# A change to a kernel

A Trainium2 kernel in Tile for eight cores. Each change is traced through the code before it is run; then its result is given, and at the end why.

## The inputs

From the reference program:

~~~python
kernel_name = 'mk_macaron_d1_jaxref_r8_7b21a2'
_drawn_inputs = setup_float32
def setup_float32(seed: int=0):
    np.random.seed(seed)
    _w = jnp.asarray
    def _L0_attn_setup():
        import jax, jax.numpy as jnp
        import numpy as np
        HIDDEN = 256
        N_HEADS = 16
        N_KV_HEADS = 4
        HEAD_DIM = 128
        THETA = 10000.0
        MASK_NEG = -2.3819763e+38
        def apply_rotary_emb(x, theta=THETA):
            B, S, H, D = x.shape
            half = D // 2
            freqs = 1.0 / theta ** (jnp.arange(0, D, 2, dtype=jnp.float32) / D)
            ang = jnp.arange(S, dtype=jnp.float32)[:, None] * freqs[None, :]
            cos = jnp.cos(ang)[None, :, None, :]
            sin = jnp.sin(ang)[None, :, None, :]
            xf = x.astype(jnp.float32)
            x1, x2 = (xf[..., :half], xf[..., half:])
            real = x1 * cos - x2 * sin
            imag = x1 * sin + x2 * cos
            return jnp.concatenate([real, imag], axis=-1).astype(x.dtype)
        key = jax.random.key(0)
        k1, k2, k3 = jax.random.split(key, 3)
        B, S = (2, 256)
        lim_qkv = 1.0 / np.sqrt(HIDDEN)
        lim_o = 1.0 / np.sqrt(N_HEADS * HEAD_DIM)
        x = jax.random.normal(k1, (B, S, HIDDEN), dtype=jnp.float32)
        Wqkv = jax.random.uniform(k2, (HIDDEN, (N_HEADS + 2 * N_KV_HEADS) * HEAD_DIM), minval=-lim_qkv, maxval=lim_qkv, dtype=jnp.float32)
        Wo = jax.random.uniform(k3, (N_HEADS * HEAD_DIM, HIDDEN), minval=-lim_o, maxval=lim_o, dtype=jnp.float32)
        return {'x': x, 'Wqkv': Wqkv, 'Wo': Wo}
    _L0_attn_in = _L0_attn_setup()
    def _L0_ffn_setup():
        import jax, jax.numpy as jnp
        import numpy as np
        B, T, D, F, E, K = (2, 128, 256, 96, 16, 2)
        key = jax.random.key(0)
        k0, k1, k2, k3, k4 = jax.random.split(key, 5)
        scale = 0.02
        return {'x': jax.random.normal(k0, (B, T, D), dtype=jnp.float32), 'router_w': jax.random.normal(k1, (D, E), dtype=jnp.float32) * scale, 'gate_w': jax.random.normal(k2, (E, D, F), dtype=jnp.float32) * scale, 'up_w': jax.random.normal(k3, (E, D, F), dtype=jnp.float32) * scale, 'down_w': jax.random.normal(k4, (E, F, D), dtype=jnp.float32) * scale}
    _L0_ffn_in = _L0_ffn_setup()
    _d = {'L0_attn_x': _L0_attn_in['x'], 'L0_attn_Wqkv': _L0_attn_in['Wqkv'], 'L0_attn_Wo': _L0_attn_in['Wo'], 'L0_ffn_router_w': _L0_ffn_in['router_w'], 'L0_ffn_gate_w': _L0_ffn_in['gate_w'], 'L0_ffn_up_w': _L0_ffn_in['up_w'], 'L0_ffn_down_w': _L0_ffn_in['down_w']}
    _x0 = _d['L0_attn_x']
    _d['L0_attn_x'] = jax.random.normal(jax.random.fold_in(jax.random.key(0), 1), (4, 512, 256), dtype=_x0.dtype)
    del _x0
    return _d
def setup_float32(seed=0):
    import zlib
    import numpy as np
    out = dict(_drawn_inputs(seed))
    spreads = {}
    factors = {'L0_ffn_router_w': 8.0,
     'L0_ffn_gate_w': 7.789,
     'L0_ffn_up_w': 7.719,
     'L0_ffn_down_w': 7.69}
    for name, (base, spread) in spreads.items():
        noise = np.random.default_rng([zlib.crc32(name.encode()), seed]).standard_normal(out[name].shape)
        drawn = base * np.exp(spread * noise) if base else spread * noise
        out[name] = jnp.asarray(drawn.astype(out[name].dtype))
    for name, factor in factors.items():
        out[name] = (out[name] * factor).astype(out[name].dtype)
    return out
def setup_inputs():
    return {k: jnp.asarray(v).astype(jnp.bfloat16) for k, v in setup_float32(0).items()}
~~~

## The kernel

This version passes the check below.

~~~python
import numpy as np
import ml_dtypes
from concourse import mybir, bass
from concourse.libnrt import PhysicalAddress
import concourse.replica_groups as rg
dt = mybir.dt
A = mybir.ActivationFunctionType
OP = mybir.AluOpType
F32, F16, BF = dt.float32, dt.float16, dt.bfloat16
PSUM = bass.MemoryType.PSUM
ENG = mybir.EngineType
def input_shard_spec():
    return {"L0_attn_x": (("core_a", "core_b"), None, None)}
def _tables():
    half = 64
    fr = 1.0 / 10000.0 ** (np.arange(0, 128, 2, dtype=np.float64) / 128)
    cs = np.zeros((2, 128, 2, 256), np.float32)
    bias = np.zeros((2, 128, 2), np.float32)
    for h in range(2):
        pos = np.concatenate([h * 128 + np.arange(128), (3 - h) * 128 + np.arange(128)])
        ang = (pos[None, :].astype(np.float32) * fr[:, None].astype(np.float32)).astype(np.float64)
        c, s = np.cos(ang), np.sin(ang)
        cs[h, :half, 0] = c
        cs[h, half:, 0] = c
        cs[h, :half, 1] = -s
        cs[h, half:, 1] = s
        bias[h, :, 0] = 0.0 if h == 1 else -1e30
        bias[h, :, 1] = 0.0 if h == 0 else -1e30
    msk = np.zeros((2, 128, 2, 4, 128), np.float32)
    for h in range(2):
        blk = (h, 3 - h, 1 - h, 2 + h)
        for t in range(2):
            qp = blk[t] * 128 + np.arange(128)
            for i in range(4):
                kp = blk[i] * 128 + np.arange(128)
                msk[h, :, t, i] = np.where(kp[None, :] <= qp[:, None], 0.0, -1e30)
    sel = np.zeros((16, 4, 128), np.float32)
    for j in range(4):
        for p in range(128):
            e = 4 * j + p // 32
            sel[e, j, p] = 0.25
    perm = np.zeros((128, 128), np.float32)
    for d in range(128):
        perm[(d + 64) % 128, d] = 1.0
    return (cs.astype(ml_dtypes.bfloat16), bias, sel.astype(np.float16), np.eye(128, dtype=np.float16),
            perm.astype(ml_dtypes.bfloat16), msk.reshape(2, 128, 2, 512).astype(ml_dtypes.bfloat16))
def kernel(tc, ins, outs):
    nc = tc.nc
    x = ins["L0_attn_x"]
    wqkv_d, wo_d = ins["L0_attn_Wqkv"], ins["L0_attn_Wo"]
    rw_d, gw_d, uw_d, dw_d = (ins["L0_ffn_" + n] for n in ("router_w", "gate_w", "up_w", "down_w"))
    out = outs[0]
    cs_n, bias_n, sel_n, id_n, perm_n, msk_n = _tables()
    cs_d = nc.inline_tensor(cs_n, name="rope_cs")
    bias_d = nc.inline_tensor(bias_n, name="part_bias")
    sel_d = nc.inline_tensor(sel_n, name="sel_tab")
    perm_d = nc.inline_tensor(perm_n, name="perm_tab")
    msk_d = nc.inline_tensor(msk_n, name="mask_tab")
    id_d = nc.inline_tensor(id_n, name="ident_tab")
    from contextlib import ExitStack
    with ExitStack() as es:
        cst = es.enter_context(tc.tile_pool(name="cst", bufs=1))
        sm = es.enter_context(tc.tile_pool(name="sm", bufs=4))
        wk = es.enter_context(tc.tile_pool(name="wk", bufs=3))
        ps = es.enter_context(tc.tile_pool(name="ps", bufs=3, space=PSUM))
        gw = cst.tile([128, 2, 1536], BF, name="gw")
        uw = cst.tile([128, 2, 1536], BF, name="uw")
        def load_gu(eng, w, wd, j, k):
            eng.dma_start(out=w[:, k, j * 384:(j + 1) * 384].rearrange("d (e f) -> d e f", e=4),
                          in_=wd[4 * j:4 * j + 4, k * 128:(k + 1) * 128, :].rearrange("e d f -> d e f"))
        wz = cst.tile([128, 512], BF, name="wz")
        nc.vector.memset(wz[:], 0.0)
        hv = nc.vector.partition_id() % 2
        gat = [cst.tile([128, 8, 256], BF, name="gat%d" % t) for t in range(2)]
        xb4 = cst.tile([128, 4, 256], BF, name="xb4")
        xsrc = x[0].rearrange("(a p) d -> p a d", p=128)
        nc.sync.dma_start(out=xb4[:, 0:2], in_=xsrc[:, 0:2])
        nc.scalar.dma_start(out=xb4[:, 2:4], in_=xsrc[:, 2:4])
        ident = cst.tile([128, 128], F16, name="ident")
        nc.scalar.dma_start(out=ident[:], in_=id_d[:])
        load_gu(nc.sync, gw, gw_d, 0, 0)
        load_gu(nc.scalar, gw, gw_d, 0, 1)
        load_gu(nc.sync, uw, uw_d, 0, 0)
        load_gu(nc.sync, uw, uw_d, 0, 1)
        rw = cst.tile([128, 2, 16], BF, name="rw")
        nc.sync.dma_start(out=rw[:], in_=rw_d.rearrange("(k p) e -> p k e", p=128))
        for j in range(1, 4):
            for (w, wd) in ((gw, gw_d), (uw, uw_d)):
                for k in range(2):
                    load_gu(nc.sync, w, wd, j, k)
            if j == 1:
                sel = cst.tile([16, 4, 128], F16, name="sel")
                nc.sync.dma_start(out=sel[:], in_=sel_d[:])
        pid = nc.sync.partition_id()
        hh = pid % 2
        dw = cst.tile([128, 12, 256], BF, name="dw")
        nc.sync.dma_start(out=dw[:].rearrange("p (j c) d -> p j c d", c=3),
                          in_=dw_d.rearrange("e f d -> (e f) d").rearrange("(j p c) d -> p j c d", j=4, c=3))
        wqkv = cst.tile([128, 2, 3072], BF, name="wqkv")
        wsrc = wqkv_d.rearrange("(k p) f -> p k f", p=128)
        nc.sync.dma_start(out=wqkv[:, :, 2048:3072], in_=wsrc[:, :, 2048:3072])
        nc.sync.dma_start(out=wqkv[:, :, 0:1024], in_=wsrc[:, :, 0:1024])
        perm = cst.tile([128, 128], BF, name="perm")
        nc.sync.dma_start(out=perm[:], in_=perm_d[:])
        cs = cst.tile([128, 2, 256], BF, name="cs")
        nc.sync.dma_start(out=cs[:], in_=cs_d[bass.ds(hh, 1)].rearrange("o p a t -> (o p) a t"))
        pb = cst.tile([128, 2], F32, name="pb")
        nc.sync.dma_start(out=pb[:], in_=bias_d[bass.ds(hh, 1)].rearrange("o p a -> (o p) a"))
        nc.sync.dma_start(out=wqkv[:, :, 1024:2048], in_=wsrc[:, :, 1024:2048])
        wo = cst.tile([128, 16, 256], BF, name="wo")
        nc.sync.dma_start(out=wo[:], in_=wo_d.rearrange("(h p) d -> p h d", p=128))
        msk = cst.tile([128, 2, 512], BF, name="msk")
        nc.sync.dma_start(out=msk[:], in_=msk_d[bass.ds(hh, 1)].rearrange("o p t k -> (o p) t k"))
        ones = cst.tile([128, 128], BF, name="ones")
        nhalf = cst.tile([128, 1], F32, name="nhalf")
        nc.gpsimd.memset(nhalf[:], -0.5)
        dmy = cst.tile([128, 1], F32, name="dmy")
        nc.scalar.activation(dmy[:], nhalf[:, 0:1], A.Silu)
        kv = [cst.tile([128, 1028], BF, name="kv%d" % t) for t in range(2)]
        kvp = [cst.tile([128, 1028], BF, name="kvp%d" % t) for t in range(2)]
        kT, vA, kTp, vAp = ([q[t][:, a:b].rearrange("p (g d) -> p g d", g=4) for t in range(2)]
                            for (q, a, b) in ((kv, 0, 512), (kv, 512, 1028), (kvp, 0, 512), (kvp, 512, 1028)))
        for t in range(2):
            nc.gpsimd.memset(vA[t][:, :, 128:129], 1.0)
        nc.gpsimd.memset(ones[:], 1.0)
        def pa(shape=(128, 512), d=F32, name="pa"):
            return ps.tile(list(shape), d, name=name, tag="pa")
        def pv(shape=(128, 512), d=F32, name="pv"):
            return ps.tile(list(shape), d, name=name, tag="pv")
        vcopy, acopy = nc.vector.tensor_copy, nc.scalar.copy
        def tsl(t):
            return slice(t * 128, (t + 1) * 128)
        xs = [xb4[:, bass.ds(hv, 1)].rearrange("p o d -> p (o d)"),
              xb4[:, bass.ds(3 - hv, 1)].rearrange("p o d -> p (o d)")]
        class Ln:
            def __init__(self, xin, add=None):
                self.x, self.add = xin, add
                self.t = {}
            def tile(self, pool, shape, d, name):
                if name not in self.t:
                    self.t[name] = pool.tile(shape, d, name=name)
                return self.t[name]
            def s0(self):
                nc.vector.tensor_tensor(self.x, self.add[0], self.add[1], op=OP.add)
            def s1(self):
                self.st = self.tile(sm, [128, 6], F32, "st")
                nc.vector.bn_stats(self.st[:], self.x)
            def s2(self):
                self.mv = self.tile(sm, [128, 2], F32, "mv")
                nc.vector.bn_aggr(self.mv[:], self.st[:])
            def s3(self):
                ve = self.tile(sm, [128, 1], F32, "ve")
                nc.vector.tensor_scalar(ve[:], self.mv[:, 1:2], 1e-5, None, OP.add)
                self.rs = self.tile(sm, [128, 1], F32, "rs")
                nc.gpsimd.tensor_tensor(self.rs[:], ve[:], nhalf[:], op=OP.pow)
            def s4(self):
                self.xm = self.tile(wk, [128, 256], F32, "xm")
                nc.vector.tensor_scalar(self.xm[:], self.x, self.mv[:, 0:1], None, OP.subtract)
            def a(self):
                if self.add:
                    self.s0()
                self.s1(); self.s2(); self.s3(); self.s4()
                return self
            def b(self):
                self.hi = self.tile(wk, [128, 256], F16, "hi")
                nc.vector.tensor_scalar(self.hi[:], self.xm[:], self.rs[:], None, OP.mult)
                return self
            def c(self):
                self.lo = self.tile(wk, [128, 256], F16, "lo")
                nc.vector.scalar_tensor_tensor(self.lo[:], self.xm[:], self.rs[:], self.hi[:], OP.mult, OP.subtract)
                return self
        def tpose(src, xT, t, cp):
            tp = (pv if cp is vcopy else pa)(shape=(128, 2, 128), d=F16, name="tp")
            for k in range(2):
                nc.tensor.transpose(tp[:, k], src[:, k * 128:(k + 1) * 128], ident[:])
            cp(xT[:, :, tsl(t)], tp[:])
        class Moe:
            def __init__(self, nm):
                self.xT = cst.tile([128, 2, 256], F16, name="xT" + nm)
                self.lT = cst.tile([128, 2, 256], F16, name="lT" + nm)
                self.cT = cst.tile([16, 256], F16, name="cT" + nm)
                self.cb = [cst.tile([128, 4, 128], F16, name="cb%d%s" % (t, nm)) for t in range(2)]
                self.hs = {(t, j): cst.tile([128, 3, 128], F16, name="h%d%d%s" % (t, j, nm))
                           for t in range(2) for j in range(4)}
                self.ln, self.gu, self.su, self.ch = {}, {}, {}, {}
            def t_hi(self, t):
                tpose(self.ln[t].hi, self.xT, t, vcopy)
            def t_lo(self, t, cp):
                tpose(self.ln[t].lo, self.lT, t, cp)
            def router(self, tl):
                n = len(tl)
                lg = pv(shape=(128, n, 16), name="lg")
                for q, t in enumerate(tl):
                    i = 0
                    for src in (self.xT, self.lT):
                        for k in range(2):
                            nc.tensor.matmul(lg[:, q], src[:, k, tsl(t)], rw[:, k], start=i == 0, stop=i == 3)
                            i += 1
                m8 = sm.tile([128, n, 8], F32, name="m8_%d" % n)
                for q in range(n):
                    nc.vector.max(m8[:, q], lg[:, q])
                ss = sm.tile([128, n, 1], F32, name="ss%d" % n)
                nc.vector.tensor_tensor(ss[:], m8[:, :, 0:1], m8[:, :, 1:2], op=OP.add)
                z = sm.tile([128, n, 16], F32, name="z%d" % n)
                nc.vector.scalar_tensor_tensor(z[:], lg[:], 2.0, ss[:].broadcast_to([128, n, 16]), OP.mult, OP.subtract)
                th = sm.tile([128, n, 16], F32, name="th%d" % n)
                nc.scalar.activation(th[:], z[:], A.Tanh, scale=0.5)
                mk = sm.tile([128, n, 16], F32, name="mk%d" % n)
                nc.vector.tensor_tensor(mk[:], lg[:], m8[:, :, 1:2].broadcast_to([128, n, 16]), op=OP.is_ge)
                ch = sm.tile([128, n, 16], F16, name="ch%d" % n)
                nc.vector.scalar_tensor_tensor(ch[:], th[:], 1.0, mk[:], OP.add, OP.mult)
                for q, t in enumerate(tl):
                    self.ch[t] = ch[:, q]
            def ctr(self, tl):
                n = len(tl)
                ct = pv(shape=(16, n, 128), d=F16, name="ct")
                for q, t in enumerate(tl):
                    nc.tensor.transpose(ct[:, q], self.ch[t], ident[:])
                nc.vector.tensor_copy(self.cT[:, tl[0] * 128:(tl[-1] + 1) * 128], ct[:].rearrange("p t q -> p (t q)"))
            def cbm(self, t, cp):
                c = (pv if cp is vcopy else pa)(shape=(128, 4, 128), name="cp")
                for j in range(4):
                    nc.tensor.matmul(c[:, j], sel[:, j], self.cT[:, tsl(t)], start=True, stop=True)
                cp(self.cb[t][:], c[:])
            def gum(self, t, j):
                if (t, j) not in self.gu:
                    self.gu[t, j] = (pa(shape=(128, 3, 128), name="gp"), pv(shape=(128, 3, 128), name="up"))
                gp, up = self.gu[t, j]
                for (acc, w) in ((gp, gw), (up, uw)):
                    for c in range(3):
                        for k in range(2):
                            nc.tensor.matmul(acc[:, c], w[:, k, j * 384 + c:j * 384 + c + 382:3],
                                             self.xT[:, k, tsl(t)], start=k == 0, stop=k == 1)
            def act(self, t, j):
                gp, up = self.gu[t, j]
                s = wk.tile([128, 3, 128], F32, name="s")
                nc.scalar.activation(s[:], gp[:], A.Silu)
                su = wk.tile([128, 3, 128], F16, name="su", bufs=8)
                nc.vector.tensor_tensor(su[:], s[:], up[:], op=OP.mult)
                self.su[t, j] = su
            def hm(self, t, j, eng=None):
                (eng or nc.vector).tensor_tensor(self.hs[t, j][:], self.su[t, j][:],
                                                 self.cb[t][:, j:j + 1].broadcast_to([128, 3, 128]), op=OP.mult)
            def down(self, t, y, js):
                for j in js:
                    for c in range(3):
                        nc.tensor.matmul(y[:], self.hs[t, j][:, c], dw[:, 3 * j + c],
                                         start=(j == 0 and c == 0), stop=(j == 3 and c == 2))
        def ytile(t):
            return ps.tile([128, 256], F32, name="y%d" % t, tag="py", bufs=2)
        es.enter_context(tc.manual_schedule(engines={ENG.PE, ENG.DVE, ENG.Activation}))
        x1 = cst.tile([128, 2, 256], F32, name="x1")
        aT = cst.tile([128, 2, 256], F16, name="aT")
        m = Moe("a")
        wps = ps.tile([128, 512], F32, name="warm", tag="py", bufs=2)
        def warm(*ns):
            for n in ns:
                nc.tensor.matmul(wps[:, 0:n], wz[:, 0:128], wz[:, 0:n], start=True, stop=True)
        warm(*(48,) * 88)
        l0, l1 = m.ln[0], m.ln[1] = Ln(xs[0]), Ln(xs[1])
        l0.a(); l1.s1(); l1.s2(); l1.s3(); l1.s4(); l0.b()
        m.t_hi(0)
        warm(512)
        l1.b()
        m.t_hi(1)
        l0.c(); l1.c()
        warm(512)
        m.gum(0, 0); m.act(0, 0)
        for t in range(2):
            m.t_lo(t, acopy)
        m.gum(1, 0)
        m.router([0, 1])
        m.act(1, 0)
        m.gum(0, 1); m.act(0, 1)
        m.gum(1, 1)
        m.ctr([0, 1])
        m.act(1, 1)
        m.cbm(0, acopy); m.cbm(1, acopy)
        m.gum(0, 2); m.act(0, 2)
        m.hm(0, 0, nc.gpsimd); m.hm(0, 1, nc.gpsimd); m.hm(1, 0, nc.gpsimd)
        m.gum(0, 3); m.act(0, 3)
        m.hm(0, 2)
        m.gum(1, 2)
        m.hm(0, 3)
        m.act(1, 2)
        m.hm(1, 1, nc.gpsimd)
        y = ytile(0)
        m.down(0, y, range(4))
        la = [Ln(x1[:, 0], (y[:], xs[0])), None]
        m.gum(1, 3)
        la[0].s0(); m.hm(1, 2); la[0].s1(); la[0].s2(); la[0].s3()
        la[0].s4()
        m.act(1, 3)
        m.hm(1, 3)
        nc.scalar.activation(dmy[:], m.su[1, 3][:, 0, 0:1], A.Exp, scale=0.0)
        la[0].b()
        y = ytile(1)
        m.down(1, y, range(3))
        tpose(la[0].hi, aT, 0, vcopy)
        m.down(1, y, [3])
        la[1] = Ln(x1[:, 1], (y[:], xs[1]))
        groups = [list(range(8))]
        def target(base, r):
            return PhysicalAddress.from_phys(rg.logical_to_physical_core_id(base + r))
        kraw = cst.tile([128, 4, 256], BF, name="kraw")
        raw = [cst.tile([128, 16, 128], BF, name="raw%d" % t) for t in range(2)]
        rot = [cst.tile([128, 16, 128], BF, name="rot%d" % t) for t in range(2)]
        qT = [cst.tile([128, 16, 128], BF, name="qT%d" % t) for t in range(2)]
        qc = {}
        def Kp(t):
            kp = pa(shape=(128, 4, 128), name="kp")
            for g in range(4):
                for k in range(2):
                    c0 = 2048 + g * 128
                    nc.tensor.matmul(kp[:, g], wqkv[:, k, c0:c0 + 128], aT[:, k, tsl(t)], start=k == 0, stop=k == 1)
            nc.scalar.copy(kraw[:, :, tsl(t)], kp[:])
        def Vp(t):
            vp = pa(shape=(128, 4, 128), name="vp")
            for k in range(2):
                nc.tensor.matmul(vp[:], aT[:, k, tsl(t)], wqkv[:, k, 2560:3072], start=k == 0, stop=k == 1)
            nc.scalar.copy(vA[t][:, :, 0:128], vp[:])
        rps = {}
        def Kr(t):
            rps[t] = pv(shape=(128, 4, 128), name="rp")
            nc.tensor.matmul(rps[t][:], perm[:], kraw[:, :, tsl(t)], start=True, stop=True)
        def Kf(t):
            kc = wk.tile([128, 4, 128], BF, name="kc")
            ks = wk.tile([128, 4, 128], BF, name="ks")
            nc.vector.tensor_tensor(kc[:], kraw[:, :, tsl(t)], cs[:, 0:1, tsl(t)].broadcast_to([128, 4, 128]), op=OP.mult)
            nc.vector.tensor_tensor(ks[:], rps[t][:], cs[:, 1:2, tsl(t)].broadcast_to([128, 4, 128]), op=OP.mult)
            nc.vector.tensor_tensor(kT[t], kc[:], ks[:], op=OP.add)
        def Qp(t, g):
            qp = pa(shape=(128, 4, 128), name="qp")
            for a in range(4):
                for k in range(2):
                    c0 = g * 512 + a * 128
                    nc.tensor.matmul(qp[:, a], wqkv[:, k, c0:c0 + 128], aT[:, k, tsl(t)], start=k == 0, stop=k == 1)
            nc.scalar.copy(raw[t][:, 4 * g:4 * g + 4], qp[:])
            if g % 2 == 1:
                hs = slice(8 * (g // 2), 8 * (g // 2) + 8)
                nc.sync.dma_start(out=rot[t][0:64, hs], in_=raw[t][64:128, hs])
                nc.sync.dma_start(out=rot[t][64:128, hs], in_=raw[t][0:64, hs])
        def Qc(t, f, eng=None):
            hs = slice(8 * f, 8 * f + 8)
            qc[t, f] = wk.tile([128, 8, 128], BF, name="qc", bufs=4)
            (eng or nc.vector).tensor_tensor(qc[t, f][:], raw[t][:, hs], cs[:, 0:1, tsl(t)].broadcast_to([128, 8, 128]), op=OP.mult)
        def Qf(t, f):
            hs = slice(8 * f, 8 * f + 8)
            qs = wk.tile([128, 8, 128], BF, name="qs")
            nc.vector.tensor_tensor(qs[:], rot[t][:, hs], cs[:, 1:2, tsl(t)].broadcast_to([128, 8, 128]), op=OP.mult)
            nc.vector.tensor_tensor(qT[t][:, hs], qc[t, f][:], qs[:], op=OP.add)
        atT = [cst.tile([128, 16, 128], BF, name="atT%d" % t) for t in range(2)]
        SC = 128.0 ** -0.5
        with tc.collective(replica_groups=groups, shared_outs=[kvp[0][:], kvp[1][:], gat[0][:], gat[1][:]], sems=4) as cc:
            def send(t):
                for arm in tc.SwitchCoreId([ENG.Pool], n=128):
                    me = arm.logical % 8
                    d = target(arm.logical - me, me ^ 1)
                    cc.remote_dma(out_ap=kvp[t][:], in_ap=kv[t][:], pid=d.pnc, routing_id=d.rid,
                                  dma_engine_mask=rg.get_dma_mask_from_physical(arm.pa.phys, d.phys),
                                  remote_sem=cc.sems[3 * t])
            Qp(0, 0); Qp(0, 1)
            la[1].a().b()
            Qc(0, 0, nc.gpsimd)
            Kp(0); Vp(0)
            tpose(la[1].hi, aT, 1, vcopy)
            Qp(0, 2)
            Kr(0)
            Kf(0)
            send(0)
            Qp(0, 3)
            Qc(0, 1, nc.gpsimd)
            Kp(1); Vp(1)
            Qp(1, 0)
            Kr(1)
            Qf(0, 0)
            Kf(1)
            Qp(1, 1)
            Qc(1, 0)
            send(1)
            Qp(1, 2)
            Qf(0, 1)
            Qp(1, 3)
            Qc(1, 1)
            for t in range(2):
                cc.wait_inc(cc.sems[3 * t], 16, acquire=[kvp[t][:]])
            BL = [(kT, vA, 0, 0, True, None), (kT, vA, 0, 1, False, None), (kT, vA, 1, 1, True, None),
                  (kTp, vAp, 0, 0, False, 0), (kTp, vAp, 0, 1, False, None), (kTp, vAp, 1, 1, False, 1)]
            x2 = cst.tile([128, 2, 256], F32, name="x2")
            m = Moe("b")
            pts, ans = {}, {}
            rall = [cst.tile([128, 16, 1], F32, name="rall%d" % t) for t in range(2)]
            LO, HI = 1e-25, 1e25
            bads = {}
            def flag(t):
                a = sm.tile([128, 16], F32, name="fa")
                r = rall[t][:].rearrange("p h o -> p (h o)")
                nc.vector.tensor_scalar(a[:], r, LO, None, OP.is_ge)
                ok = sm.tile([128, 16], BF, name="fok")
                nc.vector.scalar_tensor_tensor(ok[:], r, HI, a[:], OP.is_le, OP.mult)
                bads[t] = ok
            def flag2():
                fp = pv(shape=(1, 16), name="fp")
                for t in range(2):
                    nc.tensor.matmul(fp[:], ones[:, 0:1], bads[t][:], start=t == 0, stop=t == 1)
                tot = sm.tile([1, 1], F32, name="ftot")
                nc.vector.tensor_reduce(tot[:], fp[:], axis=mybir.AxisListType.X, op=OP.add)
                bad = sm.tile([1, 1], dt.int32, name="fbad")
                nc.vector.tensor_scalar(bad[:], tot[:], 4095.5, None, OP.is_lt)
                return bad
            def safe(t):
                if True:
                    k4 = wk.tile([128, 4, 4, 128], BF, name="k4", bufs=1)
                    for i, src in enumerate((kT[0], kT[1], kTp[0], kTp[1])):
                        nc.vector.tensor_copy(k4[:, :, i], src)
                    mx = sm.tile([128, 16], F32, name="mx")
                    for h in range(16):
                        sp = pa(name="sq")
                        nc.tensor.matmul(sp[:], qT[t][:, h], k4[:, h // 4].rearrange("p b k -> p (b k)"),
                                         start=True, stop=True)
                        sq = wk.tile([128, 512], F32, name="sqm", bufs=2)
                        nc.vector.tensor_tensor(sq[:], sp[:], msk[:, t], op=OP.add)
                        nc.vector.tensor_reduce(mx[:, h:h + 1], sq[:], axis=mybir.AxisListType.X, op=OP.max)
                    mb = sm.tile([128, 16], BF, name="mb")
                    nc.vector.tensor_copy(mb[:], mx[:])
                    mt = pv(shape=(16, 128), name="mt")
                    nc.tensor.matmul(mt[:], mb[:], ident[:], start=True, stop=True)
                    md = wk.tile([16, 16, 128], BF, name="md", bufs=1)
                    nc.vector.tensor_tensor(md[:], mt[:].rearrange("p (o q) -> p o q", o=1).broadcast_to([16, 16, 128]),
                                            ident[0:16, 0:16].rearrange("p (h o) -> p h o", o=1).broadcast_to([16, 16, 128]),
                                            op=OP.mult)
                    ns = [n for n in range(6) if BL[n][3] == t]
                    for g in range(4):
                        mp = pv(shape=(128, 4, 128), name="mp")
                        nc.tensor.matmul(mp[:], ones[0:16, :], md[:, 4 * g:4 * g + 4], start=True, stop=True)
                        ms = wk.tile([128, 4, 128], F32, name="ms", bufs=1)
                        nc.vector.tensor_copy(ms[:], mp[:])
                        o4 = pv(name="o4")
                        for i, n in enumerate(ns):
                            S(g, n, ms)
                            pt = pts[g, n][:].rearrange("p h q -> p (h q)")
                            nc.tensor.matmul(o4[:], BL[n][1][BL[n][2]][:, g, 0:128], pt,
                                             start=i == 0, stop=i == len(ns) - 1)
                        for n in ns[1:]:
                            nc.vector.tensor_tensor(pts[g, ns[0]][:], pts[g, ns[0]][:], pts[g, n][:], op=OP.add)
                        l4 = pv(name="l4")
                        nc.tensor.matmul(l4[:], ones[:], pts[g, ns[0]][:].rearrange("p h q -> p (h q)"),
                                         start=True, stop=True)
                        ri = wk.tile([128, 512], F32, name="ri", bufs=1)
                        nc.vector.reciprocal(ri[:], l4[:])
                        nc.vector.tensor_tensor(atT[t][:, 4 * g:4 * g + 4].rearrange("p h q -> p (h q)"), o4[:], ri[:],
                                                op=OP.mult)
                    ys = yo[t] if t == 1 else ytile(t)
                    for h in range(16):
                        nc.tensor.matmul(ys[:], atT[t][:, h], wo[:, h], start=h == 0, stop=h == 15)
                    if t == 0:
                        nc.vector.tensor_tensor(x2[:, t], ys[:], x1[:, t], op=OP.add)
            def S(g, n, md=None):
                kk, vv, bi, t, diag, bcol = BL[n]
                sp = pa(shape=(128, 4, 128), name="sp")
                nc.tensor.matmul(sp[:], kk[bi][:, g], qT[t][:, 4 * g:4 * g + 4], start=True, stop=True)
                if md is not None:
                    sd = wk.tile([128, 4, 128], F32, name="sqm", bufs=2)
                    nc.vector.tensor_tensor(sd[:], sp[:], md[:], op=OP.subtract)
                    sp = sd
                pt = wk.tile([128, 4, 128], BF, name="pt", bufs=16)
                if bcol is None:
                    nc.scalar.activation(pt[:], sp[:], A.Exp, scale=SC)
                else:
                    nc.scalar.activation(pt[:], sp[:], A.Exp, scale=SC, bias=pb[:, bcol:bcol + 1])
                if diag:
                    nc.gpsimd.affine_select(out=pt[:], in_=pt[:], pattern=[[0, 4], [1, 128]],
                                            compare_op=OP.is_ge, fill=0.0, base=0, channel_multiplier=-1)
                pts[g, n] = pt
            def AV(g, t, jp):
                if jp == 0:
                    ans[g, t] = wk.tile([128, 4, 128], F16, name="an", bufs=5)
                an = ans[g, t]
                ns = [n for n in range(6) if BL[n][3] == t]
                op = pv(shape=(128, 2, 129), name="op")
                for j in range(2):
                    for i, n in enumerate(ns):
                        nc.tensor.matmul(op[:, j], pts[g, n][:, 2 * jp + j], BL[n][1][BL[n][2]][:, g],
                                         start=i == 0, stop=i == len(ns) - 1)
                rl = rall[t][:, 4 * g + 2 * jp:4 * g + 2 * jp + 2]
                nc.vector.reciprocal(rl, op[:, :, 128:129])
                nc.vector.tensor_tensor(an[:, 2 * jp:2 * jp + 2], op[:, :, 0:128],
                                        rl.broadcast_to([128, 2, 128]), op=OP.mult)
            def T(g, t):
                tp = pv(shape=(128, 4, 128), d=F16, name="tp2")
                for j in range(4):
                    nc.tensor.transpose(tp[:, j], ans[g, t][:, j], ident[:])
                nc.vector.tensor_copy(atT[t][:, 4 * g:4 * g + 4], tp[:])
            yo = {}
            def O(t, hs):
                if t not in yo:
                    yo[t] = ytile(t)
                for h in hs:
                    nc.tensor.matmul(yo[t][:], atT[t][:, h], wo[:, h], start=h == 0, stop=h == 15)
            def AVf(g, t):
                AV(g, t, 0)
                AV(g, t, 1)
            S(0, 0); S(1, 0)
            S(0, 3); S(1, 3)
            S(2, 0); S(3, 0)
            Qf(1, 0)
            AVf(0, 0)
            S(2, 3)
            AVf(1, 0)
            S(3, 3)
            AVf(2, 0)
            S(0, 1)
            AVf(3, 0)
            S(0, 2)
            Qf(1, 1)
            flag(0)
            T(0, 0)
            S(0, 4)
            T(1, 0)
            S(0, 5)
            T(2, 0)
            S(1, 1)
            T(3, 0)
            S(1, 2)
            O(0, range(0, 6))
            AV(0, 1, 0)
            S(1, 4)
            O(0, range(6, 12))
            S(1, 5)
            AV(0, 1, 1)
            O(0, range(12, 16))
            m.ln[0] = Ln(x2[:, 0], (yo[0][:], x1[:, 0])).a()
            S(2, 1)
            AV(1, 1, 0)
            m.ln[0].b()
            S(2, 2)
            T(0, 1)
            AV(1, 1, 1)
            m.ln[0].c()
            S(2, 4)
            m.t_hi(0)
            S(2, 5)
            T(1, 1)
            m.t_lo(0, vcopy)
            S(3, 1)
            AV(2, 1, 0)
            m.router([0])
            S(3, 2)
            O(1, range(0, 4))
            S(3, 4)
            AV(2, 1, 1)
            S(3, 5)
            m.ctr([0])
            O(1, range(4, 8))
            T(2, 1)
            m.cbm(0, vcopy)
            nc.scalar.activation(dmy[:], pts[3, 5][:, 0, 0:1], A.Silu, scale=0.0)
            AV(3, 1, 0)
            AV(3, 1, 1)
            flag(1)
            T(3, 1)
            bad = flag2()
            O(1, range(8, 12))
            O(1, range(12, 16))
            v = nc.values_load(bad[0:1, 0:1], engines=(ENG.PE, ENG.Activation, ENG.DVE, ENG.Pool), min_val=0, max_val=1,
                               skip_runtime_bounds_check_because="is_lt gives 0 or 1")
            with tc.If(v > 0):
                safe(0)
                m.ln[0].add = None
                m.ln[0].a().b()
                m.t_hi(0)
                m.ln[0].c()
                m.t_lo(0, vcopy)
                m.router([0])
                m.ctr([0])
                m.cbm(0, vcopy)
                safe(1)
                nc.scalar.activation(dmy[:], m.ln[0].rs[:], A.Silu, scale=0.0)
            l1 = m.ln[1] = Ln(x2[:, 1], (yo[1][:], x1[:, 1]))
            m.gum(0, 0)
            l1.s0(); l1.s1()
            m.act(0, 0)
            l1.s2(); l1.s3(); l1.s4()
            m.gum(0, 1); m.act(0, 1)
            l1.b()
            m.hm(0, 0)
            m.gum(0, 2)
            m.t_hi(1)
            l1.c()
            m.act(0, 2)
            m.hm(0, 1)
            m.gum(0, 3)
            m.t_lo(1, acopy)
            m.act(0, 3)
            y = ytile(0)
            m.down(0, y, [0, 1])
            m.router([1])
            m.hm(0, 2)
            m.gum(1, 0); m.act(1, 0)
            m.hm(0, 3)
            m.gum(1, 1); m.act(1, 1)
            m.ctr([1])
            m.gum(1, 2); m.act(1, 2)
            m.cbm(1, acopy)
            m.gum(1, 3)
            m.hm(1, 0); m.hm(1, 1)
            m.act(1, 3)
            m.hm(1, 2); m.hm(1, 3)
            m.down(0, y, [2, 3])
            def fin2(t, y):
                nc.vector.tensor_tensor(gat[t][:, t], y[:], x2[:, t], op=OP.add)
                for arm in tc.SwitchCoreId([ENG.Pool], n=128):
                    me = arm.logical % 8
                    base = arm.logical - me
                    if me == 0:
                        tot = 0
                        for r in range(1, 8):
                            mk = rg.get_dma_mask_from_physical(target(base, r).phys, arm.pa.phys)
                            tot += bin(mk).count("1")
                        cc.wait_inc(cc.sems[1 + t], tot, acquire=[gat[t][:]])
                    else:
                        d = target(base, 0)
                        mk = rg.get_dma_mask_from_physical(arm.pa.phys, d.phys)
                        b, h = me // 2, me % 2
                        cc.remote_dma(out_ap=gat[t][:, 2 * b + (h if t == 0 else 1 - h)], in_ap=gat[t][:, t],
                                      pid=d.pnc, routing_id=d.rid, dma_engine_mask=mk, remote_sem=cc.sems[1 + t])
                with tc.If(pid == 0):
                    for i in range(2):
                        nc.sync.dma_start(out=out.rearrange("b (k p) d -> p k b d", p=128)[:, 2 * t + i],
                                          in_=gat[t][:, i::2])
            fin2(0, y)
            y = ytile(1)
            m.down(1, y, range(4))
            fin2(1, y)
~~~

## The check

Each version is built for the chip and then run in the instruction-level simulator with its race detector on. The run must end, and the outputs must be finite and agree with the reference within bounds. A version can fail by a data race, a semaphore race, a deadlock, NaN or inf, wrong values, a read of memory that it has not written, or a refusal by the build. The simulator fills memory that was never written with NaN and refuses most reads of bytes that still belong to an earlier tile. Tile gives a tile its slot at its first write; tiles of one tag take their slots in the order in which the code first writes them, while other ready work may be reordered; a deadlock over slots is found when the kernel is built.

## Change 1, to the kernel above

~~~diff
--- before.py
+++ after.py
@@ -63,11 +63,11 @@
         sm = es.enter_context(tc.tile_pool(name="sm", bufs=4))
         wk = es.enter_context(tc.tile_pool(name="wk", bufs=3))
         ps = es.enter_context(tc.tile_pool(name="ps", bufs=3, space=PSUM))
-        gw = cst.tile([128, 2, 1536], BF, name="gw")
-        uw = cst.tile([128, 2, 1536], BF, name="uw")
-        def load_gu(eng, w, wd, j, k):
-            eng.dma_start(out=w[:, k, j * 384:(j + 1) * 384].rearrange("d (e f) -> d e f", e=4),
-                          in_=wd[4 * j:4 * j + 4, k * 128:(k + 1) * 128, :].rearrange("e d f -> d e f"))
+        gw = cst.tile([128, 4, 4, 2, 96], BF, name="gw")
+        uw = cst.tile([128, 4, 4, 2, 96], BF, name="uw")
+        def load_gu(eng, w, wd, j, a=0, b=4):
+            eng.dma_start(out=w[:, j, a:b].rearrange("p e k f -> p e (k f)"),
+                          in_=wd[4 * j + a:4 * j + b].rearrange("e (p k) f -> p e (k f)", k=2))
         wz = cst.tile([128, 512], BF, name="wz")
         nc.vector.memset(wz[:], 0.0)
         hv = nc.vector.partition_id() % 2
@@ -78,16 +78,13 @@
         nc.scalar.dma_start(out=xb4[:, 2:4], in_=xsrc[:, 2:4])
         ident = cst.tile([128, 128], F16, name="ident")
         nc.scalar.dma_start(out=ident[:], in_=id_d[:])
-        load_gu(nc.sync, gw, gw_d, 0, 0)
-        load_gu(nc.scalar, gw, gw_d, 0, 1)
-        load_gu(nc.sync, uw, uw_d, 0, 0)
-        load_gu(nc.sync, uw, uw_d, 0, 1)
+        load_gu(nc.sync, gw, gw_d, 0)
+        load_gu(nc.scalar, uw, uw_d, 0)
         rw = cst.tile([128, 2, 16], BF, name="rw")
-        nc.sync.dma_start(out=rw[:], in_=rw_d.rearrange("(k p) e -> p k e", p=128))
+        nc.sync.dma_start(out=rw[:], in_=rw_d.rearrange("(p k) e -> p k e", p=128))
         for j in range(1, 4):
             for (w, wd) in ((gw, gw_d), (uw, uw_d)):
-                for k in range(2):
-                    load_gu(nc.sync, w, wd, j, k)
+                load_gu(nc.sync, w, wd, j)
             if j == 1:
                 sel = cst.tile([16, 4, 128], F16, name="sel")
                 nc.sync.dma_start(out=sel[:], in_=sel_d[:])
@@ -169,10 +166,10 @@
                 self.lo = self.tile(wk, [128, 256], F16, "lo")
                 nc.vector.scalar_tensor_tensor(self.lo[:], self.xm[:], self.rs[:], self.hi[:], OP.mult, OP.subtract)
                 return self
-        def tpose(src, xT, t, cp):
+        def tpose(src, xT, t, cp, il=False):
             tp = (pv if cp is vcopy else pa)(shape=(128, 2, 128), d=F16, name="tp")
             for k in range(2):
-                nc.tensor.transpose(tp[:, k], src[:, k * 128:(k + 1) * 128], ident[:])
+                nc.tensor.transpose(tp[:, k], src[:, k:256:2] if il else src[:, k * 128:(k + 1) * 128], ident[:])
             cp(xT[:, :, tsl(t)], tp[:])
         class Moe:
             def __init__(self, nm):
@@ -184,9 +181,9 @@
                            for t in range(2) for j in range(4)}
                 self.ln, self.gu, self.su, self.ch = {}, {}, {}, {}
             def t_hi(self, t):
-                tpose(self.ln[t].hi, self.xT, t, vcopy)
+                tpose(self.ln[t].hi, self.xT, t, vcopy, True)
             def t_lo(self, t, cp):
-                tpose(self.ln[t].lo, self.lT, t, cp)
+                tpose(self.ln[t].lo, self.lT, t, cp, True)
             def router(self, tl):
                 n = len(tl)
                 lg = pv(shape=(128, n, 16), name="lg")
@@ -229,7 +226,7 @@
                 for (acc, w) in ((gp, gw), (up, uw)):
                     for c in range(3):
                         for k in range(2):
-                            nc.tensor.matmul(acc[:, c], w[:, k, j * 384 + c:j * 384 + c + 382:3],
+                            nc.tensor.matmul(acc[:, c], w[:, j, :, k, c:94 + c:3],
                                              self.xT[:, k, tsl(t)], start=k == 0, stop=k == 1)
             def act(self, t, j):
                 gp, up = self.gu[t, j]
~~~

### Trace

1. Hunks in order.
 - `gw`, `uw` go from `[128, 2, 1536]` to `[128, 4, 4, 2, 96]`, indexed (p, j, e, k, f), and `load_gu` moves both k halves in one DMA.
 - The first loads become `load_gu(nc.sync, gw, gw_d, 0)` and `load_gu(nc.scalar, uw, uw_d, 0)`.
 - `rw` is read as `"(p k) e -> p k e"`, and the later loads lose their k loop.
 - `tpose` gains `il`, which reads `src[:, k:256:2]`.
 - `t_hi` and `t_lo` pass `True`.
 - `gum` takes its stationary operand as `w[:, j, :, k, c:94 + c:3]`.
 - No PSUM tag, semaphore or pool count is touched.

2. Space. The old tile holds 2·1536 = 3072 bf16 values per partition, 6144 bytes. The new one holds 4·4·2·96 = 3072, also 6144 bytes. `rw` keeps its shape, so SBUF does not grow.

3. Do the two sides of the new DMA match? With a=0 and b=4, `w[:, j, 0:4]` is `[128, 4, 2, 96]`. Strides inside a partition are e 192, k 96, f 1, so `(k f)` merges to a run of 192 and the destination is `[128, 4, 192]`. The source `wd[4*j:4*j + 4]` is `[4, 256, 96]`. `"e (p k) f -> p e (k f)"` with k=2 makes d = 2p + k, with strides p 192, e 24576, k 96, f 1. There `(k f)` is again a run of 192, and the source is `[128, 4, 192]`. The partition comes from dim 0 of the SBUF side alone, as the Trainium skill's SBUF page demands. Both dtypes are bf16, so the scalar and sync queues perform no cast. A run is 384 bytes and each DMA has 512 runs, far below the descriptor limit.

4. Is every byte of `gw` and `uw` written before it is read? j=0 is written by the two first calls. The loop `for j in range(1, 4)` covers j = 1, 2, 3 for both pairs `(gw, gw_d)` and `(uw, uw_d)`. Each call writes all four e, both k and all 96 f. Four calls per tile make 4·768 = 3072 values, so nothing stays unwritten. The removed calls had no explicit wait; Tile derives the waits from the accesses to the tiles, and `gum` reads exactly `w[:, j]`, which one DMA wrote.

5. Does moving the first `uw` load to `nc.scalar` disturb that queue? It follows `xb4[:, 2:4]` and `ident` there and replaces the old `gw` k=1 load. It precedes `tc.manual_schedule`. It waits on nothing that ACT produces later, because its source is an input and its destination is fresh. No cycle can start from it. It is not a transposing DMA, so the warning about two transpose streams does not apply.

6. Which hidden index does partition p, half k hold on the activation side? For `il=True`, k=0 reads columns 0, 2, …, 254 and k=1 reads 1, 3, …, 255, 128 columns each. The last, 255, lies inside the 256-wide `hi`. After the transpose `tp[p, k, token] = hi[token, 2p + k]`, and `cp(xT[:, :, tsl(t)], tp[:])` keeps that order. Samples at k=1: p=0 gives 1, p=64 gives 129, p=127 gives 255. The weights hold d = 2p + k at the same (p, k), so each contraction pairs equal d.

7. Are the strided transpose reads legal? The input is F16 in SBUF, and k=1 starts 2 bytes in, which is a multiple of the element size. The output `tp[:, k]` remains 128 dense F16 values starting at byte 0 or 256. The Trainium skill's PSUM page warns about stepped transpose outputs and odd runs; this output is unit step, even and word aligned. The step lies on the input only. `ident` is still F16, as are `hi` and `lo`.

8. Does the router follow? `rw` from `"(p k) e -> p k e"` with p=128 gives k=2 and d = 2p + k. `router` multiplies `src[:, k, tsl(t)]` by `rw[:, k]` for `src` in `xT` and `lT`. Both are built with `il=True`, since `t_hi` and `t_lo` are their only writers. All 256 hidden values are summed once for hi and once for lo. Only the fp32 addition order changes, which could matter solely at a near tie of experts.

9. Does attention still see the old order? `tpose(la[0].hi, aT, 0, vcopy)` and its twin for t=1 omit `il`, so they take the `k * 128` slices. `wqkv` is still loaded by `"(k p) f -> p k f"`. They agree. If `aT` had been interleaved it would be wrong here, but the default False prevents it.

10. Stationary slice. c=0 gives `0:94:3`, which is 0, 3, …, 93: 32 values. c=1 gives `1:95:3`, ending at 94. c=2 gives `2:96:3`, ending at 95, inside 96. The operand is `[128, 4, 32]`, 128 columns in all, with column m = 32e + q holding f = 3q + c of expert 4j + e. The old slice `j * 384 + c` step 3 gave column 3m + c = 96e + 3q + c, the same element. For m=70: e=2, q=6, f=18+c; old 210+c = 192+18+c. So `acc[:, c]` rows keep their meaning.

11. Do consumers of those rows still fit? `sel` spreads expert `4 * j + p // 32` onto partition p, which is e = m // 32. `dw` is `"(j p c) d"`, row 384j + 3p + c = 384j + 96e + 3q + c. Both agree with step 10.

12. Is a stationary operand with two free dims allowed? Steps are [192, 4] and [3, 32], and 32·3 = 96 is not 192, so they cannot merge. The passing code's stationary operands have one free dim. The SBUF page describes an operand as one start address with step and count pairs in a 4-D layout, and names no exception for the stationary side. Both steps stay inside the partition's row and fit 16 bits. The tensor-engine page's fast weight load speaks of 4 chunks of 32 columns with one column step; it does not say what happens to a two-level pattern. How the builder counts the columns is not printed; by element count 128 match the 128 output partitions. This remains the one residual doubt.

13. Second use. `Moe("b")` goes through the same `t_hi`, `t_lo`, `gum` and `router`, the branch `tc.If(v > 0)` through the same `t_hi`, `t_lo` and `router`, and `gw`, `uw` and `rw` are not rewritten between uses. Accumulation flags `start=k == 0, stop=k == 1` are unchanged: each group closes before the next column range begins.

14. Weighing. The permutation d = 2p + k is applied to the weights, the router table and both transposed activations, and withheld from `aT`. No ordering, slot or bank changed. The riskiest new access is the stationary `w[:, j, :, k, c:94 + c:3]`. Its values are closed by `load_gu`'s `"e (p k) f -> p e (k f)"`; its shape carries a small chance of a build refusal. The forecast is a pass.

Verdict before the run: it passes the check (chance of passing: 86 in 100).

### Result

The version was refused by the build.

~~~text
AssertionError: matmul: the stationary operand (lhsT) lowers to [[3072, 128], [192, 4], [3, 32]], which must be a [K, M] pattern with exactly one free dimension (got 3 dims including the partition dim); slice or rearrange lhsT so its free dims merge (the compiler back end: "RHS AP can only have one free dimension")
~~~

## Why change 1 failed

Another version passed the same check. Against the failing version (the hunks that bear on the fault; 4 others are left out):

~~~diff
--- before.py
+++ after.py
@@ -63,11 +63,11 @@
         sm = es.enter_context(tc.tile_pool(name="sm", bufs=4))
         wk = es.enter_context(tc.tile_pool(name="wk", bufs=3))
         ps = es.enter_context(tc.tile_pool(name="ps", bufs=3, space=PSUM))
-        gw = cst.tile([128, 4, 4, 2, 96], BF, name="gw")
-        uw = cst.tile([128, 4, 4, 2, 96], BF, name="uw")
-        def load_gu(eng, w, wd, j, a=0, b=4):
-            eng.dma_start(out=w[:, j, a:b].rearrange("p e k f -> p e (k f)"),
-                          in_=wd[4 * j + a:4 * j + b].rearrange("e (p k) f -> p e (k f)", k=2))
+        gw = cst.tile([128, 2, 1536], BF, name="gw")
+        uw = cst.tile([128, 2, 1536], BF, name="uw")
+        def load_gu(eng, w, wd, j, k):
+            eng.dma_start(out=w[:, k, j * 384:(j + 1) * 384].rearrange("d (e f) -> d e f", e=4),
+                          in_=wd[4 * j:4 * j + 4, k * 128:(k + 1) * 128, :].rearrange("e d f -> d e f"))
         wz = cst.tile([128, 512], BF, name="wz")
         nc.vector.memset(wz[:], 0.0)
         hv = nc.vector.partition_id() % 2
~~~

The new layout puts the k halves between expert and column: `gw = cst.tile([128, 4, 4, 2, 96], BF, name="gw")`, indexed (p, j, e, k, f). `gum` then takes its stationary operand as `w[:, j, :, k, c:94 + c:3]`. Fixing j and k leaves e, step 2·96 = 192, count 4, and every third f, step 3, count 32. Those two dims would merge only if 32·3 = 96 equalled the expert step. It is 192, because the other k half lies between two experts. The operand therefore lowers to `[[3072, 128], [192, 4], [3, 32]]`, and the build refuses it. The message gives the rule: the stationary operand must be a [K, M] pattern with exactly one free dimension.

The repair returns to `[128, 2, 1536]` with k outside the experts. Its `gum` hunk is not printed, but the five-index slice cannot address that three-dimension tile; the kernel before the change, which has the same layout and passed, reads `w[:, k, j * 384 + c:j * 384 + c + 382:3]`. There experts lie 96 apart, so the columns run at one step of 3 for 128 counts. That cures the fault by making the operand legal. The printed `load_gu` also returns to the hidden order 128k + p; the matching hunks for `rw` and `tpose` are not printed, and the refusal does not turn on them.

On a chip. The build refuses this version, so no program exists and nothing reaches a chip.

The trace in hindsight. Step 12 found the exact operand, the steps `[192, 4]` and `[3, 32]`, and that they cannot merge. It kept this as "the one residual doubt" but gave it too little weight. It assumed that the 4-D operand layout on the SBUF page holds for the stationary side, and that 128 elements in all is enough. That page describes operands in general. The step itself noted that the passing code's stationary operands have one free dim, and that fast weight load is described with one column step. Together with the failed merge, these printed signs called for a far lower chance than 86. The refusing rule appears in the message.

The closing step ranked this access as the riskiest, which was right, but called it "a small chance of a build refusal". Steps 6 to 11 on the index order agree with the code on recount: d = 2p + k on both sides and column 3m + c. No run tested those values.

To carry over. When a relayout changes a matmul's stationary slice, check that its free dims merge into one step and count: here the outer step 192 had to equal 32·3 = 96. A matching element count does not make the operand legal.
